# A change to a kernel

A Trainium2 kernel in Tile. Each change is traced through the code before it is run; then its result is given, and at the end why.

## The inputs

From the reference program:

~~~python
kernel_name = 'mk_gnn_resnorm_d2_gnn_r8_73d3f7'
~~~

The reference program's inputs, by name, type and shape:

~~~text
x: float32 [6250, 128]
src: int32 [106250]
dst: int32 [106250]
edge_type_40: int32 [106250]
edge_weight: float32 [106250]
L0_gnn_rFeatures: float32 [40, 128]
L0_gnn_relation_weights: float32 [40, 128, 128]
L0_gnn_loop_weight: float32 [128, 128]
L1_gnn_W1: float32 [128, 128]
L1_gnn_W2: float32 [128, 128]
L1_gnn_b1: float32 [1, 128]
L1_gnn_b2: float32 [1, 128]
~~~

## The kernel

This version passes the check below. Parts that the changes do not touch are left out, as marked.

~~~python
import math
from contextlib import ExitStack
import concourse.bass as bass
from concourse import mybir
F32 = mybir.dt.float32
F16 = mybir.dt.float16
I32 = mybir.dt.int32
AF = mybir.ActivationFunctionType
ALU = mybir.AluOpType
AX = mybir.AxisListType
PSUM = bass.MemoryType.PSUM
DRAM = bass.MemoryType.DRAM
P = 128
N, E, D, R = 6250, 106250, 128, 40
NT = 49
CH = 831
J = 11
BL = 11
PB = 22
MARGIN = 42
EPS = 1e-5
GS = 4
SX, SW = 2.0 ** 4, 2.0 ** 8
SA0 = 2.0 ** -2
SX1, SEW = 2.0 ** 12, 2.0 ** 8
NG = 15
GC = 32
CP = NG * GC
TX = NT + 4
GW = 256
SG = 2.0 ** 6
SLOTS = 4
RAW = 24
PERM = 0.27
NEG = 7
def span_tiles(c0, c1, reach):
    lo = (c0 * P * N) // E - MARGIN
    hi = -((-c1 * P * N) // E) + reach + MARGIN
    return max(0, lo // P), min(NT - 1, hi // P)
def blocks(first):
    return [(c, min(c + BL, CH) - c) + span_tiles(c, min(c + BL, CH) - 1, J) for c in range(first, CH, BL)]
B0 = blocks(0)
B1 = blocks(CP)
B2 = []
for g_ in range(NG):
    lo_ = (g_ * GC * P * N) // E - MARGIN
    for h_ in range(2):
        B2.append((max(0, (lo_ + h_ * P) // P), min(NT - 1, (lo_ + 2 * MARGIN + h_ * P + P - 1) // P)))
def touching(spans):
    return [[b for b, (lo, hi) in enumerate(spans) if lo <= t <= hi] for t in range(NT)]
TB = [touching(x) for x in ([b[2:] for b in B0], [b[2:] for b in B1], B2)]
OWN = [max(0, min(NT - 4, ((g * GC * P * N) // E - 30) // P)) for g in range(NG)]
def emit(tc, a, out, force=False):
    nc = tc.nc
    with ExitStack() as ctx:
        bad = ctx.enter_context(tc.tile_pool(name="bad", bufs=1)).tile([1, 1], I32, name="bad")
        with ExitStack() as fast:
            fast_path(fast, nc, tc, a, out, bad)
        if force:
            nc.vector.memset(bad, 1)
        v = nc.values_load(bad[0:1, 0:1], min_val=0, max_val=1)
        with tc.If(v > 0):
            with ExitStack() as gen:
                general_path(gen, nc, tc, a, out)
def general_path(ctx, nc, tc, a, out):
    pool = lambda name, bufs, **k: ctx.enter_context(tc.tile_pool(name=name, bufs=bufs, **k))
    cst, wk = pool("gcst", 1), pool("gwk", 1)
    dr = pool("gdr", 1, space=DRAM)
    ps = pool("gps", 1, space=PSUM)
    V, S, PE, G, SP = nc.vector, nc.scalar, nc.tensor, nc.gpsimd, nc.sync
    RW = D + 4
    rows = NT * P + P
    agg = dr.tile([rows, RW], F32, name="gagg")
    lap = dr.tile([rows, RW], F32, name="glap")
    x1 = dr.tile([NT * P, D], F32, name="gx1")
    eye, wr, iloop = (cst.tile(s, F32, name=n) for n, s in (("geye", [P, P]), ("gwr", [P, R, D]), ("giloop", [P, P])))
    w1, w2, b1, b2 = (cst.tile([P, P], F32, name=n) for n in ("gw1", "gw2", "gb1", "gb2"))
    iot = cst.tile([P, R], F32, name="giot")
    spare, tri, zero = (cst.tile(s, F32, name=n) for n, s in (("gspare", [P, 1]), ("gtri", [P, P]), ("gzero", [P, RW])))
    SP.dma_start(eye, a["eye"])
    SP.dma_start(wr, a["wrel"])
    SP.dma_start(iloop, a["loop"])
    SP.dma_start(w1, a["W1"])
    SP.dma_start(w2, a["W2"])
# ... lines 85 to 88 left out
    SP.dma_start(tri, a["tri"])
    V.tensor_tensor(out=iloop, in0=iloop, in1=eye, op=ALU.add)
    V.tensor_tensor(out=b1, in0=b1, in1=b2, op=ALU.add)
    V.memset(zero, 0.0)
# ... lines 93 to 95 left out
    def rsqrt(v):
        s, t = wk.tile([P, 1], F32, name="grs"), wk.tile([P, 1], F32, name="grt")
        S.activation(s, v, AF.Sqrt)
        V.reciprocal(s, s)
        V.tensor_tensor(out=t, in0=s, in1=s, op=ALU.mult)
        V.tensor_tensor(out=t, in0=t, in1=v, op=ALU.mult)
        V.tensor_scalar(t, t, -0.5, 1.5, op0=ALU.mult, op1=ALU.add)
        V.tensor_tensor(out=s, in0=s, in1=t, op=ALU.mult)
        return s
    def layer_norm(y):
        st, mv = wk.tile([P, 6], F32, name="gst"), wk.tile([P, 2], F32, name="gmv")
        V.bn_stats(st, y)
        V.bn_aggr(mv, st)
        ve = wk.tile([P, 1], F32, name="gve")
        V.tensor_scalar(ve, mv[:, 1:2], EPS, None, op0=ALU.add)
        r = rsqrt(ve)
        V.tensor_scalar(y, y, mv[:, 0:1], r[:, 0:1], op0=ALU.subtract, op1=ALU.mult)
    def flip(v, name):
        p = ps.tile([P, P], F32, name="gflip")
        PE.transpose(p, v, eye)
        o = wk.tile([P, P], F32, name=name)
        V.tensor_copy(o, p)
        return o
    def row_gather(name, table, idx, width):
        h = wk.tile([P, width], F32, name=name)
        G.indirect_dma_start(out=h, out_offset=None, in_=table,
                             in_offset=bass.IndirectOffsetOnAxis(ap=idx[:, 0:1], axis=0))
        return h
    def edges(layer):
        sums = lap if layer else agg
        with tc.For_i(0, CH, 1) as c:
            si, di, ti = (wk.tile([P, 1], I32, name=n) for n in ("gsi", "gdi", "gti"))
            for o, k in ((si, "srcT"), (di, "dstT"), (ti, "typT")):
                SP.dma_start(o, a[k][:, bass.ds(c, 1)])
            m = wk.tile([P, RW], F32, name="gm")
            V.memset(m, 0.0)
            h = row_gather("gh", x1 if layer else a["x"], si, D)
            if layer:
                w = wk.tile([P, 1], F32, name="gw")
                SP.dma_start(w, a["ewT"][:, bass.ds(c, 1)])
                V.tensor_scalar(m[:, 0:D], h, w[:, 0:1], None, op0=ALU.mult)
            else:
                tf = wk.tile([P, 1], F32, name="gtf")
                V.tensor_copy(tf, ti)
                V.tensor_scalar(m[:, D:D + 1], tf, R - 0.5, None, op0=ALU.is_lt)
                tm, tmi = wk.tile([P, 1], F32, name="gtm"), wk.tile([P, 1], I32, name="gtmi")
# ... lines 142 to 145 left out
                mask = wk.tile([P, R], F32, name="gmask")
                V.tensor_scalar(mask, iot, tf[:, 0:1], None, op0=ALU.is_equal)
                hT = flip(h, "ghT")
                for r in range(R):
                    p = ps.tile([P, P], F32, name="gmsg", bufs=2)
                    PE.matmul(p, hT, wr[:, r, :], start=True, stop=True)
                    V.scalar_tensor_tensor(m[:, 0:D], p, mask[:, r:r + 1], m[:, 0:D], op0=ALU.mult, op1=ALU.add)
            df = wk.tile([P, 1], F32, name="gdf")
            V.tensor_copy(df, di)
            dT = flip(df.to_broadcast([P, P]), "gdT")
            same = wk.tile([P, P], F32, name="gsame")
            V.tensor_scalar(same, dT, df[:, 0:1], None, op0=ALU.is_equal)
            p = ps.tile([P, RW], F32, name="gsum")
            PE.matmul(p, same, m, start=True, stop=True)
            old = row_gather("gold", sums, di, RW)
            V.tensor_tensor(out=old, in0=old, in1=p, op=ALU.add)
            before, nb = wk.tile([P, P], F32, name="gbefore"), wk.tile([P, 1], F32, name="gnb")
            V.tensor_tensor(out=before, in0=same, in1=tri, op=ALU.mult)
            V.tensor_reduce(nb, before, axis=AX.X, op=ALU.max)
            to, toi = wk.tile([P, 1], F32, name="gto"), wk.tile([P, 1], I32, name="gtoi")
# ... lines 166 to 170 left out
    def load(name, table, t, width):
        o = wk.tile([P, width], F32, name=name)
        SP.dma_start(o, table[bass.ds(t * P, P), :])
        return o
    edges(0)
    with tc.For_i(0, NT, 1) as t:
        g, y = load("gg", agg, t, RW), load("gy", a["x"], t, D)
        gT = flip(g[:, 0:D], "ggT")
        z = ps.tile([P, P], F32, name="gz")
        PE.matmul(z, gT, iloop, start=True, stop=True)
        dg = wk.tile([P, 1], F32, name="gdg")
        V.tensor_scalar(dg, g[:, D:D + 1], 1.0, None, op0=ALU.max)
        r = rsqrt(dg)
        hh = wk.tile([P, P], F32, name="ghh")
        S.activation(hh, z, AF.Relu, scale=r[:, 0:1])
        V.tensor_tensor(out=y, in0=y, in1=hh, op=ALU.add)
        layer_norm(y)
        SP.dma_start(x1[bass.ds(t * P, P), :], y)
    edges(1)
    with tc.For_i(0, NT, 1) as t:
        g, y = load("gg", lap, t, RW), load("gy", x1, t, D)
        gT, yT = flip(g[:, 0:D], "ggT"), flip(y, "gyT")
        aa, bb = wk.tile([P, P], F32, name="gaa"), wk.tile([P, P], F32, name="gbb")
        V.tensor_tensor(out=aa, in0=gT, in1=yT, op=ALU.add)
        V.tensor_tensor(out=bb, in0=gT, in1=yT, op=ALU.mult)
        z = ps.tile([P, P], F32, name="gz")
        PE.matmul(z, aa, w1, start=True, stop=False)
        PE.matmul(z, bb, w2, start=False, stop=True)
        o, ss, sq = (wk.tile(s, F32, name=n) for n, s in (("go", [P, P]), ("gss", [P, 1]), ("gsq", [P, P])))
        V.tensor_tensor(out=o, in0=z, in1=b1, op=ALU.add)
        V.scalar_tensor_tensor(o, o, 0.2, o, op0=ALU.mult, op1=ALU.max)
        S.activation(sq, o, AF.Square, accum_out=ss)
        V.tensor_scalar(ss, ss, 1e-24, None, op0=ALU.max)
        r = rsqrt(ss)
        V.scalar_tensor_tensor(y, o, r[:, 0:1], y, op0=ALU.mult, op1=ALU.add)
        layer_norm(y)
        SP.dma_start(out[bass.ds(t * P, P), :], y)
def fast_path(ctx, nc, tc, a, out, bad):
    V, S, PE, G, SP = nc.vector, nc.scalar, nc.tensor, nc.gpsimd, nc.sync
    def pools(stack):
        return lambda name, bufs, **k: stack.enter_context(tc.tile_pool(name=name, bufs=bufs, **k))
    pool = pools(ctx)
    cst = pool("cst", 1)
    dr = pool("dr", 1, space=DRAM)
    psS = pool("psS", 3, space=PSUM)
    psT = pool("psT", 1, space=PSUM)
    psC = pool("psC", 1, space=PSUM)
    psM = pool("psM", 2, space=PSUM)
    psZ = pool("psZ", 1, space=PSUM)
    table0 = dr.tile([NT * P, 2 * D], F16, name="table0")
    table1 = dr.tile([NT * P, 2 * D], F16, name="table1")
    x1d = dr.tile([NT * P, D], F32, name="x1d")
    slots = dr.tile([NG, TX * P], F16, name="slots")
    def tiles_of(t, n):
        return slice(t * P, (t + n) * P)
    srcT = cst.tile([P, CH], I32, name="srcT")
    key = cst.tile([P, CH], F32, name="key")
    rel = cst.tile([P, CH], F16, name="rel")
    ewh = cst.tile([P, CH], F16, name="ewh")
    ewl = cst.tile([P, CH], F16, name="ewl")
    io16 = cst.tile([P, R * J], F16, name="io16")
    eye = cst.tile([P, P], F32, name="eye")
    ey16 = cst.tile([P, P], F16, name="ey16")
    pid = cst.tile([P, 1], F32, name="pid")
    ones = cst.tile([P, 1], F32, name="ones")
    w1 = cst.tile([P, P], F32, name="w1")
    w2 = cst.tile([P, P], F32, name="w2")
    bias = cst.tile([P, P], F32, name="bias")
    ioj = cst.tile([P, J, PB], F16, name="ioj")
    io4 = cst.tile([P, GW, 4], F16, name="io4")
    nr = [cst.tile([rows, NT, SLOTS], F16, name=f"nr{i}") for i, rows in enumerate((BL * J, BL * J, P))]
    dsr = cst.tile([P, NG, 56], F16, name="dsr")
    wsl = cst.tile([P, NG, TX], F32, name="wsl")
    ok = cst.tile([P, 8], F32, name="ok")
# ... lines 245 to 247 left out
    whi = c0.tile([P, R, D], F16, name="whi")
    wlo = c0.tile([P, R, D], F16, name="wlo")
    rfh = c0.tile([R, D], F16, name="rfh")
    rfl = c0.tile([R, D], F16, name="rfl")
    iloop = c0.tile([P, P], F32, name="iloop")
    typ = c0.tile([P, CH], F16, name="typ")
    st16 = c0.tile([P, CP], F16, name="st16")
    sl16 = c0.tile([P, CP], F16, name="sl16")
    dg16 = c0.tile([P, CP], F16, name="dg16")
    rank = c0.tile([P, CP], F16, name="rank")
    ior = c0.tile([P, R, PB], F16, name="ior")
    iot = c0.tile([P, TX, GC], F16, name="iot")
    iok = c0.tile([P, P, GC // 2], F16, name="iok")
    seg = c0.tile([P, TX, GC], F16, name="seg")
    tri = c0.tile([P, P], F16, name="tri")
    ones40 = c0.tile([R, 1], F16, name="ones40")
    degp = c0.tile([BL * J, len(B0)], F16, name="degp")
    nid0 = c0.tile([BL * J, len(B0)], F32, name="nid0")
    nid1 = c0.tile([BL * J, len(B1)], F32, name="nid1")
    nid2 = c0.tile([P, 2 * NG], F32, name="nid2")
    neg = c0.tile([P, P], F16, name="neg")
    mxw = c0.tile([P, 4], F32, name="mxw")
    mxx = c0.tile([P, 13], F32, name="mxx")
# ... lines 271 to 274 left out
    def gather(table, c, raw=False):
        h = hp.tile([P, D] if raw else [P, 2 * D], F32 if raw else F16, name=f"h{c}", tag="h")
        G.indirect_dma_start(out=h, out_offset=None, in_=table,
                             in_offset=bass.IndirectOffsetOnAxis(ap=srcT[:, c:c + 1], axis=0))
        return h
    start = ExitStack()
    st = pools(start)("st", 2)
    dstT = st.tile([P, CH], I32, name="dstT", bufs=1)
    typT = st.tile([P, CH], I32, name="typT", bufs=1)
    dfi = st.tile([P, CH], I32, name="dfi", tag="tmp")
    dgi = st.tile([P, NG], I32, name="dgi", bufs=1)
# ... lines 286 to 288 left out
    SP.dma_start(dfi, a["dfirst"].to_broadcast([P, CH]))
    S.dma_start(dgi, a["gfirst"].to_broadcast([P, NG]))
    PF = 5
    hs = {c: gather(a["x"], c, True) for c in range(PF)}
    XP = 5
    PIECES = [(t, min(NT, t + XP)) for t in range(0, NT, XP)]
    def const(o, name):
        rows, n = o.shape[0], math.prod(o.shape[1:])
        f = o if len(o.shape) == 2 else o.rearrange("p a b -> p (a b)")
        for q in range(0, n, 512):
            m = min(512, n - q)
            t = st.tile([P, 512], F32, name=f"k_{name}{q}", tag="k")
            v = a[name][:, q:q + m]
            SP.dma_start(t[:rows, :m], v if v.shape[0] == rows else v.to_broadcast([rows, m]))
            S.activation(f[:, q:q + m], t[:rows, :m], AF.Copy)
    const(io16, "iota")
    relf = st.tile([P, CH], F32, name="relf", tag="tmp")
    V.tensor_tensor(out=relf, in0=dstT, in1=dfi, op=ALU.subtract)
    V.scalar_tensor_tensor(key, typT, float(J), relf, op0=ALU.mult, op1=ALU.add)
    V.tensor_copy(rel, relf)
    V.tensor_copy(typ, typT)
    for t0, t1 in PIECES:
        n = t1 - t0
        xp = st.tile([P, XP, D], F32, name=f"xs{t0}", tag="xs")
        stg = st.tile([P, XP, 2 * D], F16, name=f"stg{t0}", tag="stg")
        SP.dma_start(xp[:, :n, :], a["x"][t0 * P:t1 * P, :].rearrange("(t p) d -> p t d", p=P))
        S.activation(stg[:, :n, 0:D], xp[:, :n, :], AF.Copy, scale=SX)
        V.scalar_tensor_tensor(stg[:, :n, D:2 * D], xp[:, :n, :], SX, stg[:, :n, 0:D],
                               op0=ALU.mult, op1=ALU.subtract)
        SP.dma_start(table0[t0 * P:t1 * P, :].rearrange("(t p) d -> p t d", p=P), stg[:, :n, :])
# ... lines 319 to 325 left out
    for q in range(8):
        sl = slice(q * 5, q * 5 + 5)
        wr[q] = st.tile([P, 5, D], F32, name=f"wr{q}", tag="wr")
        SP.dma_start(wr[q], a["wrel"][:, sl, :])
        S.activation(whi[:, sl, :], wr[q], AF.Copy, scale=SW)
        V.scalar_tensor_tensor(wlo[:, sl, :], wr[q], SW, whi[:, sl, :], op0=ALU.mult, op1=ALU.subtract)
    rf = st.tile([R, D], F32, name="rf", bufs=1)
    bias2 = st.tile([P, P], F32, name="bias2", bufs=1)
    SP.dma_start(rf, a["rF"])
    SP.dma_start(iloop, a["loop"])
    SP.dma_start(w1, a["W1"])
    SP.dma_start(w2, a["W2"])
    SP.dma_start(bias, a["b1"].to_broadcast([P, D]))
    SP.dma_start(bias2, a["b2"].to_broadcast([P, D]))
    ew = st.tile([P, CH], F32, name="ew", tag="tmp")
# ... lines 341 to 343 left out
    V.memset(ok, 1.0)
    S.activation(rfh, rf, AF.Copy, scale=SX * SW)
    V.scalar_tensor_tensor(rfl, rf, SX * SW, rfh, op0=ALU.mult, op1=ALU.subtract)
    V.tensor_tensor(out=iloop, in0=iloop, in1=eye, op=ALU.add)
    V.tensor_tensor(out=bias, in0=bias, in1=bias2, op=ALU.add)
    S.activation(ewh, ew, AF.Copy, scale=SEW)
    V.scalar_tensor_tensor(ewl, ew, SEW, ewh, op0=ALU.mult, op1=ALU.subtract)
    for nid, name in ((nid0, "n0"), (nid1, "n1"), (nid2, "n2")):
        rows, n = nid.shape
        ni = st.tile([P, 80], I32, name=f"i_{name}", tag="ni")
        of = st.tile([P, 1], F32, name=f"o_{name}", tag="no")
# ... lines 355 to 363 left out
    for i, v in enumerate(nr):
        rows = v.shape[0]
        ni = st.tile([P, NT * SLOTS], I32, name=f"ni{i}", tag="nri")
        of = st.tile([P, NT * SLOTS], F32, name=f"of{i}", tag="nro")
        SP.dma_start(ni[:rows], a[f"nr{i}"])
        SP.dma_start(of[:rows], a[f"no{i}"])
        V.tensor_tensor(out=v.rearrange("p t s -> p (t s)"), in0=ni[:rows], in1=of[:rows], op=ALU.add)
# ... lines 371 to 375 left out
    sh = st.tile([P, CP], I32, name="sh", tag="tmp")
    V.tensor_scalar(sh, srcT[:, 0:CP], 7, None, op0=ALU.arith_shift_right)
    V.tensor_copy(st16, sh)
    sa = st.tile([P, CP], I32, name="sa", tag="tmp")
    V.tensor_scalar(sa, srcT[:, 0:CP], P - 1, None, op0=ALU.bitwise_and)
    V.tensor_copy(sl16, sa)
    V.tensor_tensor(out=dg16.rearrange("p (g k) -> p g k", k=GC),
                    in0=dstT[:, 0:CP].rearrange("p (g k) -> p g k", k=GC),
                    in1=dgi[:, :, None].to_broadcast([P, NG, GC]), op=ALU.subtract)
    start.close()
    gp0 = pool0("gp0", 2)
    pm = pool0("pm", 1)
    def hold(wk, col, rows, v, op, cmp, bound, absolute=False):
        m = wk.tile([P, 1], F32, name="hold", tag="hold")
        V.tensor_reduce(m[:rows], v, axis=AX.X, op=op, apply_absolute_value=absolute)
        V.scalar_tensor_tensor(ok[:rows, col:col + 1], m[:rows], bound, ok[:rows, col:col + 1], op0=cmp, op1=ALU.mult)
    def check_nodes(nid, name, col):
        rows, n = nid.shape
        lim = wk0.tile([P, 2 * len(B0)], F32, name=f"lim_{name}", tag="lim", bufs=1)
        t, u = (wk0.tile([P, len(B0)], F32, name=f"{x}_{name}", tag=x, bufs=1) for x in ("nlo", "nhi"))
        SP.dma_start(lim[:rows, :2 * n], a[name].to_broadcast([rows, 2 * n]))
        V.tensor_tensor(out=t[:rows, :n], in0=nid, in1=lim[:rows, 0:n], op=ALU.is_ge)
        V.tensor_tensor(out=u[:rows, :n], in0=nid, in1=lim[:rows, n:2 * n], op=ALU.is_le)
        V.tensor_tensor(out=t[:rows, :n], in0=t[:rows, :n], in1=u[:rows, :n], op=ALU.mult)
        hold(wk0, col, rows, t[:rows, :n], ALU.min, ALU.is_ge, 0.5)
    def check_w(q):
        V.tensor_reduce(mxw[:, q:q + 1], whi[:, q * 10:q * 10 + 10, :], axis=AX.XY, op=ALU.max,
                        apply_absolute_value=True)
    def check_rank():
        lim, t = (wk0.tile([P, CP], F16, name=x, tag=x, bufs=1) for x in ("rlim", "rt"))
        lim_f = wk0.tile([P, CP], F32, name="lim_f", bufs=1)
        SP.dma_start(lim_f, a["own"].to_broadcast([P, CP]))
        V.tensor_tensor(out=lim, in0=st16, in1=lim_f, op=ALU.subtract)
        V.tensor_scalar(t, lim, 3.0, None, op0=ALU.is_le)
        V.scalar_tensor_tensor(t, lim, 0.0, t, op0=ALU.is_ge, op1=ALU.mult)
        V.tensor_scalar(t, t, float(P), float(P), op0=ALU.mult, op1=ALU.add)
        V.tensor_tensor(out=t, in0=t, in1=rank, op=ALU.is_ge)
        hold(wk0, 6, P, t, ALU.min, ALU.is_ge, 0.5)
# ... lines 414 to 416 left out
    checks[54] = lambda: check_nodes(nid0, "lim0", 2)
    checks[58] = lambda: hold(wk0, 3, P, ewh, ALU.max, ALU.is_le, 1.25 * SEW, True)
    checks[62] = lambda: hold(wk0, 3, R, rfh, ALU.max, ALU.is_le, 12.0 * SX * SW, True)
    checks[66] = lambda: hold(wk0, 4, P, mxw, ALU.max, ALU.is_le, SW)
    checks[70] = lambda: hold(wk0, 4, P, mxw, ALU.max, ALU.is_ge, SW / 128)
    checks[74] = lambda: check_nodes(nid1, "lim1", 2)
    checks[78] = lambda: check_nodes(nid2, "lim2", 2)
    checks[82] = lambda: hold(wk0, 7, P, dg16, ALU.min, ALU.is_ge, 0.0)
    checks[86] = lambda: hold(wk0, 7, P, dg16, ALU.max, ALU.is_le, GW - 1.0)
    def verdict(wk):
        p = psM.tile([1, 8], F32, name="pok", tag="m")
        PE.matmul(p, ones, ok, start=True, stop=True)
        t, u = (wk.tile([1, 1], F32, name=n) for n in ("nok", "nbad"))
        V.tensor_reduce(t, p, axis=AX.X, op=ALU.add)
        V.tensor_scalar(u, t, 8.0 * P - 0.5, None, op0=ALU.is_lt)
        V.tensor_copy(bad, u)
    def batch(first, b):
        return list(range(first + b * PB, min(CH, first + (b + 1) * PB)))
    def rsqrt(wk, v, r, n, tag):
        s = wk.tile([P, GS], F32, name=f"{tag}_s", tag=f"{tag}_s")[:, :n]
        t = wk.tile([P, GS], F32, name=f"{tag}_t", tag=f"{tag}_t")[:, :n]
        S.activation(s, v, AF.Sqrt)
        V.reciprocal(s, s)
        V.tensor_tensor(out=t, in0=s, in1=s, op=ALU.mult)
        V.tensor_tensor(out=t, in0=t, in1=v, op=ALU.mult)
        V.tensor_scalar(t, t, -0.5, 1.5, op0=ALU.mult, op1=ALU.add)
        V.tensor_tensor(out=r, in0=s, in1=t, op=ALU.mult)
    def norm_gen(wk, y, n, o, tag):
        st = wk.tile([P, GS, 6], F32, name=f"st_{tag}", tag="st")
        mv = wk.tile([P, GS, 2], F32, name=f"mv_{tag}", tag="mv")
        ve = wk.tile([P, GS], F32, name=f"ve_{tag}", tag="ve")
        rs = wk.tile([P, GS], F32, name=f"rs_{tag}", tag="rs")
        for k in range(n):
            V.bn_stats(st[:, k, :], y[:, k, :])
        for k in range(n):
            V.bn_aggr(mv[:, k, :], st[:, k, :])
        V.tensor_scalar(ve[:, :n], mv[:, :n, 1], EPS, None, op0=ALU.add)
        yield
        rsqrt(wk, ve[:, :n], rs[:, :n], n, "nn")
        V.scalar_tensor_tensor(ve[:, :n], mv[:, :n, 0], -1.0, rs[:, :n], op0=ALU.mult, op1=ALU.mult)
        yield
        for k in range(n):
            S.activation(o[:, k, :], y[:, k, :], AF.Identity, bias=ve[:, k:k + 1], scale=rs[:, k:k + 1])
    class Sums:
        def __init__(self, wk, oh, layer, kinds):
            self.wk, self.oh, self.layer, self.kinds, self.at = wk, oh, layer, kinds, {}
            self.of = [[(f, b) for f in kinds for b in TB[f][t]] for t in range(NT)]
        def ready(self, t):
            return all(k in self.at for k in self.of[t])
        def put(self, keys, T, scale, tag):
            n = max(c + m for _, c, m in keys)
            ah = self.wk.tile([P, GW], F16, name=f"ah{tag}", tag="ah")
            al = self.wk.tile([P, GW], F16, name=f"al{tag}", tag="al")
            S.activation(ah[:, :n], T[:, :n], AF.Copy, scale=scale)
            V.scalar_tensor_tensor(al[:, :n], T[:, :n], scale, ah[:, :n], op0=ALU.mult, op1=ALU.subtract)
            yield
            for k, c, m in keys:
                tp = psM.tile([P, 2 * P], F16, name=f"tp{tag}_{c}", tag="m")
                PE.transpose(tp[:m, 0:P], ah[:, c:c + m], ey16)
                PE.transpose(tp[:m, P:2 * P], al[:, c:c + m], ey16)
                yield
                t = self.wk.tile([P, 2 * P], F16, name=f"at{tag}_{c}", tag="at", bufs=12 if self.layer else 10)
                S.activation(t[:m], tp[:m], AF.Copy)
                self.at[k] = (t, m)
                yield
        def node_tile(self, t, deg):
            ohs = {}
            for f in self.kinds:
                bs, rows = TB[f][t], nr[f].shape[0]
                if not bs:
                    continue
                m = max(self.at[f, b][1] for b in bs)
                o = self.oh.tile([P, P, SLOTS], F16, name=f"noh{self.layer}_{t}_{f}", tag="noh", bufs=3)
                V.tensor_tensor(out=o[:m], in0=nr[f][:m, t, None, :].to_broadcast([m, P, SLOTS]),
                                in1=io4[:m, 0:P, :], op=ALU.is_equal)
                for i, b in enumerate(bs):
                    m = self.at[f, b][1]
                    ohs[f, b] = o[:m, :, i]
            yield
            ps = psM.tile([P, P], F32, name=f"ag{self.layer}_{t}", tag="m")
            ks = self.of[t]
            for k in ks:
                w, m = self.at[k]
                PE.matmul(ps, w[:m, 0:P], ohs[k], start=k == ks[0], stop=False)
                PE.matmul(ps, w[:m, P:2 * P], ohs[k], start=False, stop=k == ks[-1])
            dg = None
            if deg is not None:
                dg = psM.tile([P, 1], F32, name=f"dg{t}", tag="m")
                for k in ks:
                    m = self.at[k][1]
                    PE.matmul(dg, ohs[k], deg[:m, k[1]:k[1] + 1], start=k == ks[0], stop=k == ks[-1])
            yield
            return ps, dg
    def node_onehot(wk, cs, tag):
        n = len(cs)
        joh = wk.tile([P, J, PB], F16, name=f"joh{tag}", tag="joh")
        V.tensor_tensor(out=joh[:, :, :n], in0=rel[:, None, cs[0]:cs[0] + n].to_broadcast([P, J, n]),
                        in1=ioj[:, :, :n], op=ALU.is_equal)
        return joh
    class Streams:
        def __init__(self, n):
            self.q = [[] for _ in range(n)]
        def step(self, which=None):
            for i, q in enumerate(self.q):
                if q and (which is None or i in which):
                    try:
                        next(q[0])
                    except StopIteration:
                        q.pop(0)
        def drain(self):
            while any(self.q):
                self.step()
    groups0 = [list(range(g, min(NT, g + GS))) for g in range(0, NT, GS)]
    open0 = {}
    sums0 = Sums(wk0, op, 0, (0,))
    def tile0_gen(t):
        g, i = divmod(t, GS)
        ts = groups0[g]
        n = len(ts)
        if i == 0:
            open0[g] = (psZ.tile([P, GS, P], F32, name=f"z{g}", tag="z"),
                        wk0.tile([P, GS], F32, name=f"dc{g}", tag="dc"),
                        gp0.tile([P, GS, P], F32, name=f"xg{g}", tag="xg"))
            SP.dma_start(open0[g][2][:, :n, :], a["x"][tiles_of(t, n), :].rearrange("(t p) d -> p t d", p=P))
        z, dc, xg = open0[g]
        ps, dg = yield from sums0.node_tile(t, degp)
        ag = wk0.tile([P, P], F32, name=f"agT{t}", tag="agT")
        S.activation(ag, ps, AF.Copy, scale=1.0 / SA0)
        V.tensor_copy(dc[:, i:i + 1], dg)
        yield
        PE.matmul(z[:, i, :], ag, iloop, start=True, stop=True)
        if t != ts[-1]:
            return
        nm = wk0.tile([P, GS], F32, name=f"nm{g}", tag="nm")
        V.tensor_scalar(dc[:, :n], dc[:, :n], 1.0, None, op0=ALU.max)
        rsqrt(wk0, dc[:, :n], nm[:, :n], n, "n0")
        yield
        h = gp0.tile([P, GS, P], F32, name=f"hh{g}", tag="hh")
        for k in range(n):
            S.activation(h[:, k, :], z[:, k, :], AF.Relu, scale=nm[:, k:k + 1])
        yield
        V.tensor_tensor(out=h[:, :n, :], in0=h[:, :n, :], in1=xg[:, :n, :], op=ALU.add)
        V.tensor_reduce(mxx[:, g:g + 1], xg[:, :n, :], axis=AX.XY, op=ALU.max, apply_absolute_value=True)
        yield
        yield from norm_gen(wk0, h, n, h, f"a{g}")
        yield
        sg = gp0.tile([P, GS, 2 * D], F16, name=f"sg{g}", tag="sg")
        S.activation(sg[:, :n, 0:D], h[:, :n, :], AF.Copy, scale=SX1)
        SP.dma_start(x1d[tiles_of(ts[0], n), :].rearrange("(t p) d -> p t d", p=P), h[:, :n, :])
        yield
        V.scalar_tensor_tensor(sg[:, :n, D:], h[:, :n, :], SX1, sg[:, :n, 0:D], op0=ALU.mult, op1=ALU.subtract)
        SP.dma_start(table1[tiles_of(ts[0], n), :].rearrange("(t p) d -> p t d", p=P), sg[:, :n, :])
    def bucket_gen(g):
        gs = slice(g * GC, (g + 1) * GC)
        own = OWN[g]
        bc = lambda v, n, w: v[:, None, :].to_broadcast([P, n, w])
        ot = pm.tile([P, TX, GC], F16, name=f"ot{g}", tag="ot")
        yield 0.95
        V.tensor_tensor(out=ot, in0=bc(st16[:, gs], TX, GC), in1=iot, op=ALU.is_equal)
        yield 0.0
        base = psM.tile([P, NT], F32, name=f"base{g}", tag="m")
        for k in range(GC):
            PE.matmul(base, tri, ot[:, 0:NT, k], start=k == 0, stop=k == GC - 1)
        yield 0.2
        V.tensor_tensor(out=ot[:, 0:NT, 0], in0=ot[:, 0:NT, 0], in1=base, op=ALU.add)
        pre = pm.tile([P, TX, GC], F16, name=f"pre{g}", tag="pre")
# ... lines 583 to 587 left out
        V.tensor_tensor(out=ot[:, 0:NT, 0], in0=st16[:, g * GC:g * GC + 1].to_broadcast([P, NT]),
                        in1=iot[:, 0:NT, 0], op=ALU.is_equal)
        yield 0.95
        V.tensor_tensor(out=pre, in0=pre, in1=ot, op=ALU.mult)
# ... lines 592 to 597 left out
        ov, no, rk = (pm.tile([P, GC], F16, name=f"{x}{g}", tag=x) for x in ("ov", "no", "rk"))
# ... lines 599 to 601 left out
        V.tensor_tensor(out=ot[:, NT:TX, :], in0=ot[:, own:own + 4, :], in1=bc(ov, 4, GC), op=ALU.mult)
        V.tensor_tensor(out=ot[:, own:own + 4, :], in0=ot[:, own:own + 4, :], in1=bc(no, 4, GC), op=ALU.mult)
        rr = []
        for q in range(2):
            yield 1.15
            r = pm.tile([P, P, GC // 2], F16, name=f"rr{g}_{q}", tag=f"rr{q}")
            V.tensor_tensor(out=r, in0=bc(rk[:, q * GC // 2:(q + 1) * GC // 2], P, GC // 2), in1=iok, op=ALU.is_equal)
            rr.append(r)
        pp = psM.tile([P, 4, TX], F32, name=f"pp{g}", tag="m")
        for q, pair in enumerate(((sl16, dg16), (ewh, ewl))):
            pay = pm.tile([P, 2, TX, GC], F16, name=f"pay{g}_{q}", tag="pay")
# ... lines 613 to 620 left out
        sf, wf = (pm.tile([P, TX], F32, name=f"{x}{g}", tag=x) for x in ("sf", "wf"))
        S.activation(sf, pp[:, 0, :], AF.Copy)
        S.activation(dsr[:, g, 0:TX], pp[:, 1, :], AF.Copy)
        S.activation(wf, pp[:, 2, :], AF.Copy, scale=SG / (SX1 * SEW))
        V.scalar_tensor_tensor(wsl[:, g, :], pp[:, 3, :], SG / (SX1 * SEW), wf, op0=ALU.mult, op1=ALU.add)
        yield 0.0
        tp = psM.tile([TX, P], F32, name=f"slt{g}", tag="m")
        PE.transpose(tp, sf, eye)
        yield 0.0
        sb = pm.tile([TX, P], F16, name=f"sb{g}", tag="sb")
# ... lines 631 to 633 left out
    def onehot(c):
        ohs[c] = op.tile([P, R * J], F16, name=f"oh{c}", tag="oh")
        V.tensor_scalar(ohs[c], io16, key[:, c:c + 1], None, op0=ALU.is_equal)
    def batch_start0(b):
        cs = batch(0, b)
        n = len(cs)
        toh = wk0.tile([P, R, PB], F16, name=f"toh{b}", tag="toh")
        V.tensor_tensor(out=toh[:, :, :n], in0=typ[:, None, cs[0]:cs[0] + n].to_broadcast([P, R, n]),
                        in1=ior[:, :, :n], op=ALU.is_equal)
        cur[b] = dict(toh=toh, joh=node_onehot(wk0, cs, f"0_{b}"),
                      cnt=psC.tile([R, PB * J], F32, name=f"cnt{b}", tag="cnt"),
                      hi=sp.tile([P, PB, R * J], F16, name=f"shi{b}", tag="shi"),
                      lo=sp.tile([P, PB, R * J], F16, name=f"slo{b}", tag="slo"))
    def chunk0(b, k, c, h):
        d = cur[b]
        if c < RAW:
            x = h
            h = hp.tile([P, 2 * D], F16, name=f"hh{c}", tag="h")
            S.activation(h[:, 0:D], x, AF.Copy, scale=SX)
            V.scalar_tensor_tensor(h[:, D:], x, SX, h[:, 0:D], op0=ALU.mult, op1=ALU.subtract)
        if c + 2 < CH:
            onehot(c + 2)
        oh = ohs.pop(c)
        ps = psS.tile([P, R * J], F32, name=f"s{c}", tag="s")
        PE.matmul(ps, h[:, 0:D], oh, start=True, stop=False)
        PE.matmul(ps, h[:, D:], oh, start=False, stop=True)
        PE.matmul(d["cnt"][:, k * J:(k + 1) * J], d["toh"][:, :, k], d["joh"][:, :, k], start=True, stop=True)
        S.activation(d["hi"][:, k, :], ps, AF.Copy)
        if c % NEG == NEG - 1:
            PE.matmul(ps, neg, d["hi"][:, k, :], start=False, stop=True, skip_group_check=True)
            S.activation(d["lo"][:, k, :], ps, AF.Copy)
        else:
            V.tensor_tensor(out=d["lo"][:, k, :], in0=ps, in1=d["hi"][:, k, :], op=ALU.subtract)
    def post0(b):
        d = cur.pop(b)
        n = len(batch(0, b))
        T = psT.tile([P, PB, J], F32, name=f"T{b}", tag="T")
        cn = wk0.tile([R, PB * J], F16, name=f"cn{b}", tag="cn")
        S.activation(cn[:, :n * J], d["cnt"][:, :n * J], AF.Copy)
        yield
        for r in range(R):
            sl = slice(r * J, (r + 1) * J)
            PE.matmul(T[:, :n, :], whi[:, r, :], d["hi"][:, :n, sl], start=r == 0, stop=False)
            PE.matmul(T[:, :n, :], whi[:, r, :], d["lo"][:, :n, sl], start=False, stop=False)
            PE.matmul(T[:, :n, :], wlo[:, r, :], d["hi"][:, :n, sl], start=False, stop=False)
            if r % 3 == 2:
                yield
        Tf = T[:, :, :].rearrange("p c j -> p (c j)")
        PE.matmul(Tf[:, :n * J], rfh, cn[:, :n * J], start=False, stop=False)
        PE.matmul(Tf[:, :n * J], rfl, cn[:, :n * J], start=False, stop=True)
        dp = psM.tile([BL * J, 2], F32, name=f"dp{b}", tag="m")
        keys = []
        for i in range(2):
            m = min(n * J - i * BL * J, BL * J)
            if m > 0:
                keys.append(((0, 2 * b + i), i * BL * J, m))
                PE.matmul(dp[:m, i:i + 1], cn[:, i * BL * J:i * BL * J + m], ones40, start=True, stop=True)
                V.tensor_copy(degp[:m, 2 * b + i:2 * b + i + 1], dp[:m, i:i + 1])
        yield
        yield from sums0.put(keys, Tf, SA0 / (SX * SW), f"0_{b}")
    str0 = Streams(2)
    nxt = [0]
    def post_tiles0(b):
        yield from post0(b)
        while nxt[0] < NT and sums0.ready(nxt[0]):
            str0.q[1].append(tile0_gen(nxt[0]))
            nxt[0] += 1
    gi, credit = 0, 0.0
    gq = bucket_gen(0)
    onehot(0)
    onehot(1)
    for c in range(CH):
        b, k = divmod(c, PB)
        pf = 5 if c < RAW else 9
        while len(hs) <= pf and c + len(hs) < CH:
            q = c + len(hs)
            hs[q] = gather(a["x"], q, True) if q < RAW else gather(table0, q)
        if c in checks:
            checks[c]()
        if c >= 36 and gq is not None:
            credit += PERM
            while credit > 0 and gq is not None:
                try:
                    credit -= next(gq) + 0.02
                except StopIteration:
                    gi += 1
                    gq = bucket_gen(gi) if gi < NG else None
        if k == 0:
            batch_start0(b)
        chunk0(b, k, c, hs.pop(c))
        if c == batch(0, b)[-1]:
            str0.q[0].append(post_tiles0(b))
        str0.step()
    while gq is not None:
        for _ in gq:
            pass
        gi += 1
        gq = bucket_gen(gi) if gi < NG else None
    str0.drain()
    check_rank()
    hold(wk0, 5, P, mxx, ALU.max, ALU.is_le, 15.0)
    hold(wk0, 5, P, mxx, ALU.max, ALU.is_ge, 0.25)
    verdict(wk0)
    l0.close()
    l1 = ctx.enter_context(ExitStack())
    pool1 = pools(l1)
    c1 = pool1("c1", 1)
    hp = pool1("hp1", 12)
    oh1 = pool1("oh1", 3)
    wk = pool1("wk1", 2)
    gp = pool1("gp1", 2)
    kp = pool1("kp", 2)
    x1s = c1.tile([P, NT, 2 * D], F16, name="x1s")
    for ts in groups0:
        SP.dma_start(x1s[:, ts[0]:ts[0] + len(ts), :],
                     table1[tiles_of(ts[0], len(ts)), :].rearrange("(t p) d -> p t d", p=P))
    sums1 = Sums(wk, oh1, 1, (1, 2))
    lists = [[t for t in range(NT) if TB[1][t]], []]
    lists[1] = [t for t in range(NT) if t not in lists[0]][::-1]
    lists = [[ts[i:i + GS] for i in range(0, len(ts), GS)] for ts in lists]
    where = {t: (s, ts) for s in range(2) for ts in lists[s] for t in ts}
    order = [[t for ts in lists[s] for t in ts] for s in range(2)]
    open1 = {}
    def tile1_gen(t):
        s, ts = where[t]
        n, i, g = len(ts), ts.index(t), ts[0]
        lo = min(ts)
        if i == 0:
            open1[g] = (gp.tile([P, GS, P], F32, name=f"lk{g}", tag=f"lk{s}"),
                        gp.tile([P, GS, P], F32, name=f"xg1_{g}", tag=f"xg{s}"))
            SP.dma_start(open1[g][1][:, :n, :], x1d[tiles_of(lo, n), :].rearrange("(t p) d -> p t d", p=P))
        lk, xg = open1[g]
        tr = psZ.tile([P, P], F32, name=f"tr{t}", tag="z")
        PE.transpose(tr, xg[:, t - lo, :], eye)
        ps, _ = yield from sums1.node_tile(t, None)
        lp, aa, bb, zb = (wk.tile([P, P], F32, name=f"{x}{t}", tag=x) for x in ("lp", "aa", "bb", "zb"))
        S.activation(lp, ps, AF.Copy)
        yield
        V.tensor_tensor(out=aa, in0=tr, in1=lp, op=ALU.add)
        V.tensor_tensor(out=bb, in0=tr, in1=lp, op=ALU.mult)
        yield
        zo = psM.tile([P, P], F32, name=f"zo{t}", tag="m")
        PE.matmul(zo, aa, w1, start=True, stop=False)
        PE.matmul(zo, bb, w2, start=False, stop=True)
        yield
        V.tensor_tensor(out=zb, in0=zo, in1=bias, op=ALU.add)
        V.scalar_tensor_tensor(lk[:, t - lo, :], zb, 0.2, zb, op0=ALU.mult, op1=ALU.max)
        if t != ts[-1]:
            return
        yield
        ss, rn = (wk.tile([P, GS], F32, name=f"{x}{g}", tag=f"{x}{s}") for x in ("ss", "rn"))
        sq = wk.tile([P, P], F32, name=f"sq{g}", tag="sq")
        for k in range(n):
            S.activation(sq, lk[:, k, :], AF.Square, accum_out=ss[:, k:k + 1])
        V.tensor_scalar(ss[:, :n], ss[:, :n], 1e-24, None, op0=ALU.max)
        yield
        rsqrt(wk, ss[:, :n], rn[:, :n], n, f"n1{s}")
        for k in range(n):
            V.scalar_tensor_tensor(lk[:, k, :], lk[:, k, :], rn[:, k:k + 1], xg[:, k, :], op0=ALU.mult, op1=ALU.add)
        yield from norm_gen(wk, lk, n, lk, f"b{g}")
        SP.dma_start(out[tiles_of(lo, n), :].rearrange("(t p) d -> p t d", p=P), lk[:, :n, :])
    str1 = Streams(3)
    done = [0, 0]
    def advance():
        for s in range(2):
            while done[s] < len(order[s]) and sums1.ready(order[s][done[s]]):
                str1.q[s].append(tile1_gen(order[s][done[s]]))
                done[s] += 1
    cur.clear()
    def batch_start1(b):
        cs = batch(CP, b)
        n = len(cs)
        joh = node_onehot(wk, cs, f"1_{b}")
        wj = []
        for nm, e in (("h", ewh), ("l", ewl)):
            w = wk.tile([P, J, PB], F16, name=f"wj{nm}{b}", tag=f"wj{nm}")
            V.tensor_tensor(out=w[:, :, :n], in0=joh[:, :, :n],
                            in1=e[:, None, cs[0]:cs[0] + n].to_broadcast([P, J, n]), op=ALU.mult)
            wj.append(w)
        cur[b] = (wj, psC.tile([P, PB, J], F32, name=f"L{b}", tag="cnt"))
    def chunk1(b, k, h):
        (wh, wl), T = cur[b]
        PE.matmul(T[:, k, :], h[:, 0:D], wh[:, :, k], start=True, stop=False)
        PE.matmul(T[:, k, :], h[:, 0:D], wl[:, :, k], start=False, stop=False)
        PE.matmul(T[:, k, :], h[:, D:], wh[:, :, k], start=False, stop=True)
    def post1(b):
        T = cur.pop(b)[1]
        n = len(batch(CP, b))
        keys = [((1, 2 * b + i), i * BL * J, min(n * J - i * BL * J, BL * J)) for i in range(2)
                if n * J > i * BL * J]
        yield from sums1.put(keys, T[:, :, :].rearrange("p c j -> p (c j)"), 1.0 / (SX1 * SEW), f"1_{b}")
        advance()
    def group_gen(g):
        kb = kp.tile([P, TX * P], F16, name=f"kb{g}", tag="kb")
        SP.dma_start(kb, slots[g:g + 1, :].to_broadcast([P, TX * P]))
        lap = psT.tile([P, GW], F32, name=f"lap{g}", tag="T")
        for q in range(0, TX, 4):
            n = min(4, TX - q)
            so = oh1.tile([P, 4 * P], F16, name=f"so{g}_{q}", tag="so")
            V.tensor_scalar(so[:, :n * P], kb[:, q * P:(q + n) * P], pid[:, 0:1], None, op0=ALU.is_equal)
            hh = psS.tile([P, 4, P], F32, name=f"g{g}_{q}", tag="s")
            gh, gl = (oh1.tile([P, 4, P], F16, name=f"{x}{g}_{q}", tag=x) for x in ("gh", "gl"))
            gw = oh1.tile([P, 4, P], F32, name=f"gw{g}_{q}", tag="gw")
            do = oh1.tile([P, GW, n], F16, name=f"do{g}_{q}", tag="do", bufs=4)
            V.tensor_tensor(out=do, in0=dsr[:, g, None, q:q + n].to_broadcast([P, GW, n]), in1=io4[:, :, 0:n],
                            op=ALU.is_equal)
            for i in range(n):
                t = q + i if q + i < NT else OWN[g] + q + i - NT
                PE.matmul(hh[:, i, :], so[:, i * P:(i + 1) * P], x1s[:, t, 0:D], start=True, stop=False)
                PE.matmul(hh[:, i, :], so[:, i * P:(i + 1) * P], x1s[:, t, D:], start=False, stop=True)
            for i in range(n):
                S.activation(gw[:, i, :], hh[:, i, :], AF.Copy, scale=wsl[:, g, q + i:q + i + 1])
            S.activation(gh[:, :n], gw[:, :n], AF.Copy)
            V.tensor_tensor(out=gl[:, :n], in0=gw[:, :n], in1=gh[:, :n], op=ALU.subtract)
            for i in range(n):
                PE.matmul(lap, gh[:, i, :], do[:, :, i], start=q + i == 0, stop=False)
                PE.matmul(lap, gl[:, i, :], do[:, :, i], start=False, stop=q + i == TX - 1)
            yield
        yield from sums1.put([((2, 2 * g), 0, P), ((2, 2 * g + 1), P, P)], lap, 1.0 / SG, f"g{g}")
        advance()
    PF = 9
    groups = iter(range(NG - 1, -1, -1))
    quads, due = NG * (-(-TX // 4) + 6), 0.0
    gather_q = []
    hs = {c: gather(table1, c) for c in range(CP, CP + PF)}
    posts = []
    for c in range(CP, CH):
        b, k = divmod(c - CP, PB)
        if c + PF < CH:
            hs[c + PF] = gather(table1, c + PF)
# ... lines 864 to 866 left out
        if c == batch(CP, b)[-1]:
            posts.append(post1(b))
        due += quads / (CH - CP)
        while due >= 1:
            due -= 1
            if not gather_q:
                g = next(groups, None)
                if g is not None:
                    gather_q.append(group_gen(g))
            str1.q[2] = gather_q
            str1.step({2})
# ... lines 878 to 882 left out
    for g in groups:
        gather_q.append(group_gen(g))
    str1.q[2] = gather_q
    for p in posts:
        for _ in p:
# ... lines 888 to 890 left out
def layout(np, x, src, dst, edge_type_40, edge_weight, L0_gnn_rFeatures, L0_gnn_relation_weights,
# ... lines 892 to 894 left out
    def cols(v, fill):
        v = np.concatenate([v, np.full(pad, fill, v.dtype)])
        return c(v.reshape(CH, P).T)
    dfirst = dst[::P]
    def nodes(bs):
        v = np.stack([np.concatenate([dfirst[c:c + n], np.repeat(dfirst[-1:], BL - n)]) for c, n, *_ in bs])
        return c_(np.repeat(v, J, axis=1).T)
    def limits(spans):
        return np.array([[lo * P for lo, _ in spans] + [hi * P + P - 1 for _, hi in spans]], np.float32)
    n0, n1 = nodes(B0), nodes(B1)
    n2 = c(np.repeat(np.repeat(dst[::P * GC][:NG], 2)[None, :], P, axis=0))
    jo = np.tile(np.arange(J), BL)[:, None]
    rel_nodes, rel_offs = [], []
    for f, (n, o) in enumerate(((n0, np.repeat(jo, n0.shape[1], 1)), (n1, np.repeat(jo, n1.shape[1], 1)),
                                (n2, np.arange(P)[:, None] + P * (np.arange(2 * NG) % 2)[None, :]))):
        pick = np.array([(TB[f][t] + [0] * SLOTS)[:SLOTS] for t in range(NT)]).ravel()
        rel_nodes.append(c(n[:, pick]))
        rel_offs.append(c((o[:, pick] - P * np.repeat(np.arange(NT), SLOTS)[None, :]).astype(np.float32)))
    f32 = lambda v: np.asarray(v, np.float32).reshape(1, -1)
    k = np.arange
    return {
# ... lines 916 to 920 left out
        "dfirst": c(dfirst[None, :]),
        "gfirst": c(dst[::P * GC][None, :NG]),
        "n0": n0, "n1": n1, "n2": n2,
        "lim0": limits([b[2:] for b in B0]), "lim1": limits([b[2:] for b in B1]), "lim2": limits(B2),
# ... lines 925 to 931 left out
        "seg": f32(np.tile(k(GC) > 0, TX)),
        "iok": f32(np.repeat(k(P) + 1, GC // 2)),
        "pid": k(P, dtype=np.float32)[:, None],
        "joff": np.tile(k(J, dtype=np.float32), BL)[:, None],
# ... lines 936 to 943 left out
def kernel(**inputs):
    import numpy as np
    import concourse.bacc as bacc
    import concourse.tile as tile
    from concourse.bass_utils import run_bass_kernel_spmd
    nc = bacc.Bacc("TRN2", target_bir_lowering=False, num_devices=1)
    arrays = {f"in_{k}": v for k, v in layout(np, **{k: np.asarray(v) for k, v in inputs.items()}).items()}
    a = {k[3:]: nc.dram_tensor(k, v.shape, mybir.dt.from_np(v.dtype), kind="ExternalInput").ap()
         for k, v in arrays.items()}
    out = nc.dram_tensor("out_0", (NT * P, D), F32, kind="ExternalOutput").ap()
    with tile.TileContext(nc) as tc:
        emit(tc, a, out)
    r = run_bass_kernel_spmd(nc, [arrays], core_ids=[0])
    return r.results[0]["out_0"][:N]
~~~

## The check

Each version is built for the chip and then run in the instruction-level simulator with its race detector on. The run must end, and the outputs must be finite and agree with the reference within bounds. A version can fail by a data race, a semaphore race, a deadlock, NaN or inf, wrong values, a read of memory that it has not written, or a refusal by the build. The simulator fills memory that was never written with NaN and refuses most reads of bytes that still belong to an earlier tile. Tile gives a tile its slot at its first write; tiles of one tag take their slots in the order in which the code first writes them, while other ready work may be reordered; a deadlock over slots is found when the kernel is built.

## Change 1, to the kernel above

~~~diff
--- before.py
+++ after.py
@@ -31,6 +31,8 @@
 SG = 2.0 ** 6
 SLOTS = 4
 RAW = 24
+TS = 7
+NS = 4
 PERM = 0.27
 NEG = 7
 def span_tiles(c0, c1, reach):
@@ -212,11 +214,10 @@
     pool = pools(ctx)
     cst = pool("cst", 1)
     dr = pool("dr", 1, space=DRAM)
-    psS = pool("psS", 3, space=PSUM)
+    psS = pool("psS", NS, space=PSUM)
     psT = pool("psT", 1, space=PSUM)
     psC = pool("psC", 1, space=PSUM)
-    psM = pool("psM", 2, space=PSUM)
-    psZ = pool("psZ", 1, space=PSUM)
+    psM = pool("psM", 6 - NS, space=PSUM)
     table0 = dr.tile([NT * P, 2 * D], F16, name="table0")
     table1 = dr.tile([NT * P, 2 * D], F16, name="table1")
     x1d = dr.tile([NT * P, D], F32, name="x1d")
@@ -534,28 +535,27 @@
         ts = groups0[g]
         n = len(ts)
         if i == 0:
-            open0[g] = (psZ.tile([P, GS, P], F32, name=f"z{g}", tag="z"),
+            open0[g] = (gp0.tile([P, GS, P], F32, name=f"hh{g}", tag="hh"),
                         wk0.tile([P, GS], F32, name=f"dc{g}", tag="dc"),
                         gp0.tile([P, GS, P], F32, name=f"xg{g}", tag="xg"))
             SP.dma_start(open0[g][2][:, :n, :], a["x"][tiles_of(t, n), :].rearrange("(t p) d -> p t d", p=P))
-        z, dc, xg = open0[g]
+        h, dc, xg = open0[g]
         ps, dg = yield from sums0.node_tile(t, degp)
         ag = wk0.tile([P, P], F32, name=f"agT{t}", tag="agT")
         S.activation(ag, ps, AF.Copy, scale=1.0 / SA0)
         V.tensor_copy(dc[:, i:i + 1], dg)
         yield
-        PE.matmul(z[:, i, :], ag, iloop, start=True, stop=True)
+        z = psM.tile([P, P], F32, name=f"z{t}", tag="m")
+        PE.matmul(z, ag, iloop, start=True, stop=True)
+        S.activation(h[:, i, :], z, AF.Relu)
         if t != ts[-1]:
             return
         nm = wk0.tile([P, GS], F32, name=f"nm{g}", tag="nm")
         V.tensor_scalar(dc[:, :n], dc[:, :n], 1.0, None, op0=ALU.max)
         rsqrt(wk0, dc[:, :n], nm[:, :n], n, "n0")
         yield
-        h = gp0.tile([P, GS, P], F32, name=f"hh{g}", tag="hh")
         for k in range(n):
-            S.activation(h[:, k, :], z[:, k, :], AF.Relu, scale=nm[:, k:k + 1])
-        yield
-        V.tensor_tensor(out=h[:, :n, :], in0=h[:, :n, :], in1=xg[:, :n, :], op=ALU.add)
+            V.scalar_tensor_tensor(h[:, k, :], h[:, k, :], nm[:, k:k + 1], xg[:, k, :], op0=ALU.mult, op1=ALU.add)
         V.tensor_reduce(mxx[:, g:g + 1], xg[:, :n, :], axis=AX.XY, op=ALU.max, apply_absolute_value=True)
         yield
         yield from norm_gen(wk0, h, n, h, f"a{g}")
@@ -671,12 +671,11 @@
         cn = wk0.tile([R, PB * J], F16, name=f"cn{b}", tag="cn")
         S.activation(cn[:, :n * J], d["cnt"][:, :n * J], AF.Copy)
         yield
-        for r in range(R):
-            sl = slice(r * J, (r + 1) * J)
-            PE.matmul(T[:, :n, :], whi[:, r, :], d["hi"][:, :n, sl], start=r == 0, stop=False)
-            PE.matmul(T[:, :n, :], whi[:, r, :], d["lo"][:, :n, sl], start=False, stop=False)
-            PE.matmul(T[:, :n, :], wlo[:, r, :], d["hi"][:, :n, sl], start=False, stop=False)
-            if r % 3 == 2:
+        for i in range(3 * R):
+            r, q = divmod(i, 3)
+            w, v = ((whi, "hi"), (whi, "lo"), (wlo, "hi"))[q]
+            PE.matmul(T[:, :n, :], w[:, r, :], d[v][:, :n, r * J:(r + 1) * J], start=i == 0, stop=False)
+            if i % TS == TS - 1:
                 yield
         Tf = T[:, :, :].rearrange("p c j -> p (c j)")
         PE.matmul(Tf[:, :n * J], rfh, cn[:, :n * J], start=False, stop=False)
@@ -690,11 +689,14 @@
                 PE.matmul(dp[:m, i:i + 1], cn[:, i * BL * J:i * BL * J + m], ones40, start=True, stop=True)
                 V.tensor_copy(degp[:m, 2 * b + i:2 * b + i + 1], dp[:m, i:i + 1])
         yield
-        yield from sums0.put(keys, Tf, SA0 / (SX * SW), f"0_{b}")
-    str0 = Streams(2)
+        return keys, Tf
+    str0 = Streams(3)
     nxt = [0]
     def post_tiles0(b):
-        yield from post0(b)
+        keys, T = yield from post0(b)
+        str0.q[2].append(put0(b, keys, T))
+    def put0(b, keys, T):
+        yield from sums0.put(keys, T, SA0 / (SX * SW), f"0_{b}")
         while nxt[0] < NT and sums0.ready(nxt[0]):
             str0.q[1].append(tile0_gen(nxt[0]))
             nxt[0] += 1
@@ -763,7 +765,7 @@
                         gp.tile([P, GS, P], F32, name=f"xg1_{g}", tag=f"xg{s}"))
             SP.dma_start(open1[g][1][:, :n, :], x1d[tiles_of(lo, n), :].rearrange("(t p) d -> p t d", p=P))
         lk, xg = open1[g]
-        tr = psZ.tile([P, P], F32, name=f"tr{t}", tag="z")
+        tr = psM.tile([P, P], F32, name=f"tr{t}", tag="m")
         PE.transpose(tr, xg[:, t - lo, :], eye)
         ps, _ = yield from sums1.node_tile(t, None)
         lp, aa, bb, zb = (wk.tile([P, P], F32, name=f"{x}{t}", tag=x) for x in ("lp", "aa", "bb", "zb"))
~~~

### Trace

1. Hunks in order.
   - Constants: `TS = 7`, `NS = 4`.
   - PSUM pools: `psS` goes from 3 to `NS` = 4, `psM` becomes `6 - NS` = 2, and `psZ` is removed.
   - `tile0_gen`: the group tile `z` becomes a per-tile `z` in `psM` tag "m". Relu writes `h` at once, the scale moves into a vector op, and `h` is named at i == 0.
   - `post0`: the 120 relation matmuls are flattened, with a yield every 7.
   - Layer 0 streams: three queues, with the put part moved to `str0.q[2]`.
   - `tile1_gen`: `tr` moves from `psZ` tag "z" to `psM` tag "m".

2. Do the banks still fit? Before: 3+1+1+2+1 = 8. After: 4+1+1+2 = 8. Each tile is at most one bank: `s` is 440 fp32 (1760 bytes), `z` and `tr` 128 fp32 (512 bytes). The Trainium skill's PSUM page gives 8 banks of 2 KiB, so space closes. The printed tiles of tag "m" are `tp`, `ag`, `dg`, `base`, `pp`, `slt`, `dp`, `pok`, `zo`, and now `z` and `tr`, over two slots.

3. `post0` flattening. i = 0 gives r = 0, q = 0: `whi` with "hi", start=True. i = 1 is `whi`/"lo"; i = 2 is `wlo`/"hi". A middle trip, i = 61: r = 20, q = 1, slice 220:231. Last, i = 119: r = 39, q = 2, slice 429:440. The products and order match the old loop; only i = 0 starts, and the `rfl` matmul stops. Yields inside: 120 // 7 = 17. The values are unchanged.

4. Can `T` of batch b+1 be written ahead of the read of `T` of batch b, with `psT` at one slot? `post0` yields 1 + 17 + 1 = 19 times, so its return comes on the 20th step, and that step does `str0.q[2].append(put0(b, keys, T))`. `step` visits queue 2 after queue 0 in the same round, so the first put step emits both reads, `S.activation(ah...` and `scalar_tensor_tensor(al...`. The put has 1 + 2·2 = 5 yields, and a batch lasts 22 chunks, so queue 2 is empty when the next put arrives. The next `T` is written after those reads. During the final drain queue 0 is still serial. Closed.

5. `tile0_gen`. The old value is relu(nm·z)+x; the new one is relu(z)·nm+x. `nm` is a positive reciprocal root of a degree clamped by `max` 1.0, so they agree within rounding. For a full group all four `h[:, i, :]` are written, one per tile, before the vector op reads `h[:, k, :]`. In the last group (49 tiles, n = 1) only index 0 is written and read. The `scalar_tensor_tensor` has SBUF operands throughout, with a [P,1] fp32 scalar. ScalarE reads PSUM `z`, which is legal.

6. Does layer 0 lock on tag "m"? The order per tile is `ps`, `dg`, then `z`. `ps` is freed by `S.activation(ag, ps...`, `dg` by `V.tensor_copy(dc...`; neither read needs a later "m" tile. `z` is written and read in one stretch without a yield. `tp` is freed by its copy to `at`. `base` and `pp` stay open across yields in `bucket_gen` (partly left out), but their printed readers name no later "m" tile: with `pp` in one slot, `ps`, `dg` and `z` pass through the other in turn. No cycle shows here.

7. `tile1_gen` holds `tr` much longer. Per step of one generator: step 1 writes `PE.transpose(tr, ...)` and builds one-hots, then yields in `node_tile`; step 2 writes `ps = psM.tile(... tag="m")`; step 3 does `S.activation(lp, ps, AF.Copy)`; step 4 does `V.tensor_tensor(out=aa, in0=tr, in1=lp...` and `bb`. So `tr` is released only after `bb`, which needs `lp`, which needs this tile's own `ps`: a later tile of the same tag. One generator alone needs two slots: `tr` and `ps`. That just fits, and a `tp` in between frees itself through its copy.

8. Can two generators be in that window together? `lists` has two streams in queues 0 and 1, and `step` advances both. The fatal order is tr_a, tr_b, ps_a: both slots are held by transposes, each waiting for a `ps` that has no slot. It arises if both take step 1 in the same round, or if stream 1 starts at round r and stream 0 at r+1 (stream 0 is visited first, so tr_1, tr_0, ps_1). Before the change `psZ` gave `tr` a single slot apart from `ps`, so tr_b merely waited for `bb` of a.

9. Do the phases meet? The exact stepping of queues 0 and 1 and of `posts` is left out; roughly one step per chunk is taken here.
   - Layer 1 has 351 chunks, starting at node 480·128·6250/106250 = 3614. B1[0] begins at tile (3614−42)//128 = 27, so list 0 is 27..48 and list 1 is 26 down to 0.
   - `quads` = 15·(14+6) = 300, and a group takes 14 + 5 yields plus its end, 20 steps. So groups finish at chunk offsets of about 23.4, 46.8, 70.2, 93.6.
   - Batches end each 22 chunks and a put takes about 6 steps, so posts finish near 27, 49, 71, 93, 115.

10. First trips. The first post readies tiles 27 and 28 near 27, while stream 1 is idle (tile 26 needs groups 14 and 13). Near 47 tile 26 starts; near 49 tile 29 starts, about two rounds apart, which escapes. Near 70 group 12 readies tile 24, and near 71 the third post readies tile 30: a one-round gap, inside the fatal window. If the left-out stepping shifts this by a round or two, the gap still moves by about 1.4 per pair (post minus group: about 2, 1, −1, −2), so it sweeps slowly across a two-round window. Later pairs bring second tiles, six steps after the first, into the same comparison. With about 22 and 27 tiles in the streams, missing every meeting is unlikely.

11. Could the scheduler escape by reordering? First writes of one tag keep code order, so ps_a cannot take a slot ahead of tr_b. Neither `tr` has another route to release: `aa` and `bb` are its only readers and both need `lp`. The slot cycle is closed and is found at the build.

12. Weighing. The pool sum, `T` lifetime, flattened matmuls and degree scaling close. The fault is `tr` sharing two "m" slots with the `ps` its reader waits on, under two interleaved streams. The only doubt is the exact phase, governed by left-out stepping lines. The forecast is a deadlock over slots in layer 1, met at the build before any values exist.

Verdict before the run: it deadlocks (chance of passing: 7 in 100).

### Result

The version deadlocked.

~~~text
DeadlockException: Deadlock detected!
Tile xg1_18_24716 (needed by I-24717, InstDMACopy from kernel.py::766) is waiting for a slot of tag 'xg1' of pool 'gp1' (bufs=2); all of that tag's slots are held by xg1_22_23225, xg1_26_21422.
Tile xg1_35_24958 (needed by I-24959, InstDMACopy from kernel.py::766) is waiting for a slot of tag 'xg0' of pool 'gp1' (bufs=2); all of that tag's slots are held by xg1_27_20881, xg1_31_22793.
Tile ag1_30_22152 (needed by I-22153, InstMatmult from kernel.py::501) is waiting for a slot of tag 'm' of pool 'psM' (bufs=2); all of that tag's slots are held by tr24_22108, tr30_22104.
Tile noh1_23_2_22801 (needed by I-22802, InstTensorTensor from kernel.py::491) is waiting for a slot of tag 'noh' of pool 'oh1' (bufs=3); all of that tag's slots are held by noh1_24_2_22110, noh1_30_1_22106, noh1_31_1_22797.
Tile L5_23480 (needed by I-23481, InstMatmult from kernel.py::818) is waiting for a slot of tag 'cnt' of pool 'psC' (bufs=1); all of that tag's slots are held by L4_22740.
Tile h602_23513 (needed by I-23516, InstDMACopy from kernel.py::278) is waiting for a slot of tag 'h' of pool 'hp1' (bufs=12); all of that tag's slots are held by h590_23140, h591_23184, h592_23231, h593_23247, h594_23289, h595_23328, h596_23368, h597_23407, h598_23444, h599_23470, h600_23487, h601_23500.
Tile kb7_25041 (needed by I-25042, InstDMACopy from kernel.py::830) is waiting for a slot of tag 'kb' of pool 'kp' (bufs=2); all of that tag's slots are held by kb8_24264, kb9_23595.
Tile wjh7_24827 (needed by I-24828, InstTensorTensor from kernel.py::812) is waiting for a slot of tag 'wjh' of pool 'wk1' (bufs=2); all of that tag's slots are held by wjh5_23476, wjh6_24099.
Tile wjl7_24829 (needed by I-24830, InstTensorTensor from kernel.py::812) is waiting for a slot of tag 'wjl' of pool 'wk1' (bufs=2); all of that tag's slots are held by wjl5_23478, wjl6_24101.
[cut]
~~~

## Trying a fix

Steps 7, 8 and 10 found it: tr24 and tr30 hold both slots of tag 'm' (psM, bufs=2), and ag1_30 waits. The message is cut. Each tr must be taken after its ps is copied to lp, so that its readers need no later slot of that tag.

~~~diff
--- before.py
+++ after.py
@@ -766,10 +766,10 @@
             SP.dma_start(open1[g][1][:, :n, :], x1d[tiles_of(lo, n), :].rearrange("(t p) d -> p t d", p=P))
         lk, xg = open1[g]
-        tr = psM.tile([P, P], F32, name=f"tr{t}", tag="m")
-        PE.transpose(tr, xg[:, t - lo, :], eye)
         ps, _ = yield from sums1.node_tile(t, None)
         lp, aa, bb, zb = (wk.tile([P, P], F32, name=f"{x}{t}", tag=x) for x in ("lp", "aa", "bb", "zb"))
         S.activation(lp, ps, AF.Copy)
         yield
+        tr = psM.tile([P, P], F32, name=f"tr{t}", tag="m")
+        PE.transpose(tr, xg[:, t - lo, :], eye)
         V.tensor_tensor(out=aa, in0=tr, in1=lp, op=ALU.add)
         V.tensor_tensor(out=bb, in0=tr, in1=lp, op=ALU.mult)
~~~

Each ps is freed by the lp copy, and each tr by aa and bb in the step that writes it; lp then comes earlier in the code. Two streams can hold two ps tiles, yet both drain without another slot of "m". Pool counts and values stay the same. The remaining risk is a tp waiting for a slot of "at" while ps, tr and zo share the other bank, or a layer 0 fault hidden by the build's refusal. Passing is likely. Chance of passing: 87 in 100.

The patched version passed the check.

The run confirms the cause and the patch: the cycle is gone and the outputs pass, though the patched version was not run on a chip. "Each tr must be taken after its ps is copied" is too strong: a slot of its own, as `psZ` gave, would break the cycle too. The patch cures the fault and keeps the change's pools; in the code the transpose now comes after `ps` is copied to `lp`.

## Why change 1 failed

The deciding rule is Tile's: first writes of one tag keep code order, so a later tile cannot take a slot ahead of an earlier one. A tile whose last reader needs a later tile of its tag therefore pins a slot. Before the change `psZ` gave `tr` a slot apart from `ps`: a second `tr` waited there, and no `tr` held a `psM` slot.

On a chip. The build stops while the instructions are being ordered, so no program exists and nothing reaches a chip.

The trace in hindsight. The forecast was right, by the right cause. Steps 7, 8 and 11 decided it and hold. The one-round gap of step 10, with tile 24 first, is off: `tr30` has the lower number and no `ps` lies between the two transposes, which fits both first steps in one round, the other case of step 8. Recounted: 300 quads over 351 chunks put 20 steps at 23.4 chunks; group 12 and the third post complete the pair that met. Steps 9 and 10 rested on left-out stepping lines and a guess of about one step per chunk; the result settles that the streams meet. Step 6 leaned on the partly hidden `bucket_gen`; the patched version leaves layer 0 as the change made it and passes, which bears that step out.

To carry over. When a tile is placed in a shared tag, check whether any of its readers needs a tile of that tag that is first written later. If so, give it a tag of its own, or write it after that tile's first write where that tile's release does not wait for it, or count one held slot per interleaved generator plus one for the tile awaited.
